# A change to a kernel

A Trainium2 kernel in Tile. Each change is traced through the code before it is run; then its result is given, and at the end why.

## The inputs

From the reference program:

~~~python
kernel_name = 'mk_adaln_d1_jaxref_r2_28e614'
~~~

The reference program's inputs, by name, type and shape:

~~~text
L0_attn_u: float32 [4, 1024, 2048]
L0_attn_Lambda_ri: float32 [64, 2]
L0_attn_p_ri: float32 [64, 2]
L0_attn_q_ri: float32 [64, 2]
L0_attn_Vc_ri: float32 [64, 64, 2]
L0_attn_Ct_ri: float32 [1, 64, 2]
L0_attn_Bp: float32 [64, 1]
L0_attn_D: float32 [1]
L0_attn_log_step: float32 [1]
L0_ffn_W: float32 [2048, 2048]
L0_ffn_bias: float32 [2048]
L0_ffn_A: float32 [16, 16, 2048]
L0_ffn_Bf: float32 [16, 2048, 16]
L0_ffn_coeffs: float32 [16]
L0_ffn_scales: float32 [16]
L0_c: float32 [4, 2048]
L0_wmod: float32 [2048, 12288]
~~~

## The kernel

This version passes the check below. Parts that the changes do not touch are left out, as marked.

~~~python
from contextlib import ExitStack
import ml_dtypes
import numpy as np
import concourse.bass as bass
import concourse.tile as tile
from concourse import mybir, bass_isa
from concourse.bass import ds
from concourse.masks import make_identity
from concourse._compat import with_exitstack
F32 = mybir.dt.float32
F16 = mybir.dt.float16
BF16 = mybir.dt.bfloat16
I32 = mybir.dt.int32
AF = mybir.ActivationFunctionType
ALU = mybir.AluOpType
AX = mybir.AxisListType
MUL, ADD, SUB = ALU.mult, ALU.add, ALU.subtract
PSUM = bass.MemoryType.PSUM
DRAM = bass.MemoryType.DRAM
RED = bass_isa.ReduceOp
P = 128
D = 2048
NB = 4
NC = D // P
HC = NC // 2
NU = 16
LNMAX = 46.0
FP_TOP = 4096.0
class Net:
    def __init__(self, ctx, tc, io):
        self.ctx, self.tc, self.nc, self.io = ctx, tc, tc.nc, io
        self.cst = ctx.enter_context(tc.tile_pool(name="cst", bufs=1))
        self.dram = ctx.enter_context(tc.tile_pool(name="scr", bufs=1, space=DRAM))
        self.acc = ctx.enter_context(tc.tile_pool(name="acc", bufs=ACC, space=PSUM))
        self.tps = ctx.enter_context(tc.tile_pool(name="tps", bufs=TPS, space=PSUM))
        self.mps = ctx.enter_context(tc.tile_pool(name="mps", bufs=1, space=PSUM))
    def const(self, name, shape, dt=F32):
        return self.cst.tile(shape, dt, tag=name, name=name)
    def pow2(self, pool, m, n, name, top=FP_TOP):
        v = self.nc.vector
        s = pool.tile([P, n], F32, tag=name + "_s", name=name + "_s")
        inv = pool.tile([P, n], F32, tag=name + "_i", name=name + "_i")
        v.tensor_scalar(inv, m, 1e-18, None, ALU.max)
        v.tensor_scalar(inv.bitcast(I32), inv.bitcast(I32), 0x7F800000, None, ALU.bitwise_and)
        v.tensor_scalar(inv, inv, 1.0 / top, None, MUL)
        v.reciprocal(s, inv)
        return s, inv
    def allmax(self, pool, m, n, name):
        r = pool.tile([P, n], F32, tag=name + "_r", name=name + "_r")
        self.nc.gpsimd.partition_all_reduce(r, m, P, RED.absmax)
        return r
    def rstd(self, pool, var, out, n, name, scale=1.0):
        v = self.nc.vector
        ve = pool.tile([P, n], F32, tag=name + "_v", name=name + "_v")
        t = pool.tile([P, n], F32, tag=name + "_t", name=name + "_t")
        v.tensor_scalar(ve, var, 0.25 * scale, 0.25e-5, MUL, ADD)
        self.nc.scalar.activation(t, ve, AF.Sqrt)
        v.reciprocal(out, t)
        v.scalar_tensor_tensor(t, ve, out, t, MUL, ADD)
        v.reciprocal(out, t)
    def s4(self, pool):
        nc, io = self.nc, self.io
        v = nc.vector
        tt, tsc, stt = v.tensor_tensor, v.tensor_scalar, v.scalar_tensor_tensor
        def T(shape, name, dt=F32):
            return pool.tile(shape, dt, tag=name, name=name)
# ... lines 67 to 70 left out
        cs = T([3, 2, D], "s4cs", BF16)
        nc.scalar.dma_start(out=cs, in_=io["t_cs"])
        one = T([3, P], "s4one", BF16)
        v.memset(one, 1.0)
        tab = T([P, 800], "s4tab")
        nc.scalar.dma_start(out=tab, in_=io["t_tab"])
        csk = tab[:, 0:32].rearrange("p (c k) -> p c k", c=2)
        tw = tab[:, 32:544].rearrange("p (c k n) -> p c k n", c=2, k=16)
        dft = tab[:, 544:800].rearrange("p (c k) -> p c k", c=2)
# ... lines 80 to 92 left out
        ts2 = T([P, 1], "s4ts")
# ... lines 94 to 96 left out
        for c in range(2):
            tt(vb[:, c, :], vc[:, :, c], bp, MUL)
        v.tensor_reduce(bq, vb, AX.X, ADD)
        coef = T([P, 8], "s4coef")
        t8 = T([P, 8], "s4t8")
        lo, hi = slice(0, 64), slice(64, 128)
        lam, pv, qv, ct = (vec[:, i, :] for i in range(4))
        for i, (x, y) in enumerate(((ct, bq), (ct, pv), (qv, bq), (qv, pv))):
            re, im = t8[:, 2 * i : 2 * i + 1], t8[:, 2 * i + 1 : 2 * i + 2]
            tt(re, x[:, 0:1], y[:, 0:1], MUL)
            stt(re, x[:, 1:2], y[:, 1:2], re, MUL, ADD)
            tt(im, x[:, 1:2], y[:, 0:1], MUL)
            stt(im, x[:, 0:1], y[:, 1:2], im, MUL, SUB)
        t8v = t8.rearrange("p (v c) -> p v c", c=2)
        cov = coef.rearrange("p (v c) -> p v c", c=2)
        v.tensor_copy(coef[lo], t8[lo])
        tsc(cov[hi, :, 0], t8v[hi, :, 1], -1.0, None, MUL)
        v.tensor_copy(cov[hi, :, 1], t8v[hi, :, 0])
        nl = T([P, 2], "s4nl")
        tsc(nl, lam, -1.0, None, MUL)
        fa = T([P, 2], "s4fa")
        v.tensor_copy(fa[lo, 0:1], nl[lo, 0:1])
        v.tensor_copy(fa[hi, 0:1], lam[hi, 1:2])
        v.memset(fa[lo, 1:2], 0.0)
        tsc(fa[hi, 1:2], ts2[hi], -1.0, None, MUL)
        rp = self.tps.tile([P, 16, 8], F32, tag="t", name="s4rp")
        w = 512
        cps = {}
        def table(c0):
            cps[c0] = [self.acc.tile([P, w], F32, tag="a", name="s4cs") for _ in range(2)]
            for i, ps in enumerate(cps[c0]):
                nc.tensor.matmul(ps, one, cs[:, i, ds(c0, w)], start=True, stop=True)
        yield
        table(0)
        table(w)
        for c0 in range(0, D, w):
            if c0 >= 2 * w:
                table(c0)
            cc, sc = cps[c0]
            wi = pool.tile([P, w], F32, tag="s4wi", name="s4wi", bufs=2)
            wr = pool.tile([P, w], F32, tag="s4wr", name="s4wr", bufs=2)
            nu = pool.tile([P, w], F32, tag="s4nu", name="s4nu", bufs=2)
            tsc(wi, sc, ts2, None, MUL)
            stt(wi, cc, nl[:, 1:2], wi, MUL, ADD)
            nc.scalar.activation(wr, cc, AF.Square, scale=nl[:, 0:1])
            tsc(nu, sc, fa[:, 1:2], None, MUL)
            stt(nu, cc, fa[:, 0:1], nu, MUL, ADD)
            nc.scalar.activation(wi, wi, AF.Square)
            tt(wr, wr, wi, ADD)
            v.reciprocal(wr, wr)
            tt(nu, nu, wr, MUL)
            yield
            for c in range(w // P):
                g = c0 // P + c
                nc.tensor.matmul(
                    rp[:, g, :], nu[:, ds(P * c, P)], coef,
                    start=(g == 0), stop=(g == NC - 1), skip_group_check=True,
                )
        r = T([P, 8, 16], "s4R")
        v.tensor_copy(r.rearrange("p v k -> p k v"), rp)
        ck, sk = csk[:, 0, :], csk[:, 1, :]
        n16 = [0]
        def new():
            n16[0] += 1
            return T([P, 16], f"s4q{n16[0]}")
        def cmul(xr, xi, yr, yi, conj=False):
            zr, zm, t, u = new(), new(), new(), new()
            tt(zr, xr, yr, MUL)
            tt(t, xi, yi, MUL)
            tt(zr, zr, t, ADD if conj else SUB)
            tt(zm, xi, yr, MUL)
            tt(u, xr, yi, MUL)
            tt(zm, zm, u, SUB if conj else ADD)
            return zr, zm
# ... lines 171 to 186 left out
        def bc(x):
            return x.unsqueeze(1).to_broadcast([P, 16, 16])
# ... lines 189 to 196 left out
        kp = self.tps.tile([P, 16], F32, tag="t", name="s4kp")
# ... lines 198 to 200 left out
    def toeplitz(self, pool):
        nc, v = self.nc, self.nc.vector
        rev = pool.tile([P, P], F32, tag="rev", name="rev")
        nc.gpsimd.memset(rev, 0.0)
        nc.gpsimd.affine_select(
            out=rev, in_=rev, compare_op=ALU.not_equal, fill=1.0, base=1 - P, pattern=[[1, P]], channel_multiplier=1
        )
        kk = pool.tile([P, 16], F32, tag="kk", name="kk")
        yield from self.s4(pool)
        v.tensor_copy(kk, self.kp)
        dt = pool.tile([1, 1], F32, tag="dt", name="dt")
        nc.scalar.dma_start(out=dt, in_=self.io["D"].unsqueeze(0))
        v.tensor_tensor(kk[0:1, 0:1], kk[0:1, 0:1], dt, ADD)
        m = pool.tile([P, 1], F32, tag="km", name="km")
        v.tensor_reduce(m, kk, AX.X, ALU.max, apply_absolute_value=True)
        s, self.kinv = self.pow2(self.cst, self.allmax(pool, m, 1, "km"), 1, "ks")
        v.tensor_scalar(kk, kk, s, None, MUL)
        kd = self.dram.tile([P + D], F32, tag="kd", name="kd")
        z = pool.tile([1, P], F32, tag="kz", name="kz")
        v.memset(z, 0.0)
        nc.scalar.dma_start(out=kd[0:P].unsqueeze(0), in_=z)
        nc.scalar.dma_start(out=kd[P:].rearrange("(a b) -> a b", b=16), in_=kk)
        kb = pool.tile([P, D], F32, tag="kb", name="kb")
        src = bass.AP(tensor=kd.tensor, offset=kd.offset + 1, ap=[[1, P], [1, D]])
        nc.scalar.dma_start(out=kb, in_=src)
        yield
        for q in range(4):
            ps = self.acc.tile([P, 512], F32, tag="a", name="kbps")
            nc.tensor.matmul(ps, rev, kb[:, ds(512 * q, 512)], start=True, stop=True)
            (v.tensor_copy if q % 2 else nc.scalar.copy)(kb[:, ds(512 * q, 512)], ps)
        kv = kb.rearrange("p (m e t) -> p m e t", e=2, t=P)
        ev, od = kv[:, :, 0, :], kv[:, :, 1, :]
        self.kf = []
        for f in range(3):
            hi = self.kpool.tile([P, HC * P], F16, tag=f"kh{f}", name=f"kh{f}")
            lo = self.kpool.tile([P, HC * P], F16, tag=f"kl{f}", name=f"kl{f}")
            h3, l3 = (x.rearrange("p (m t) -> p m t", t=P) for x in (hi, lo))
            if f == 0:
                src = ev
            else:
                src = pool.tile([P, HC, P], F32, tag="kdif", name="kdif")
                if f == 1:
                    v.tensor_scalar(src[:, 0:1], ev[:, 0:1], -1.0, None, MUL)
                    v.tensor_tensor(src[:, 1:], od[:, 0 : HC - 1], ev[:, 1:], SUB)
                else:
                    v.tensor_tensor(src, od, ev, SUB)
            v.tensor_copy(h3, src)
            v.tensor_tensor(l3, src, h3, SUB)
            self.kf.append((hi, lo))
        yield
    def prep_mod(self, pool):
        nc, v = self.nc, self.nc.vector
        self.small = pool.tile([P, 265], F32, tag="small", name="small")
        nc.sync.dma_start(out=self.small, in_=self.io["small"])
        c = self.small[:, 201:265].rearrange("p (b j) -> p b j", j=16)
        th = pool.tile([P, NB, 16], F32, tag="mth", name="mth")
        nc.scalar.activation(th, c, AF.Tanh, scale=0.5)
        v.tensor_scalar(th, th, 0.5, 0.5, MUL, ADD)
        v.tensor_tensor(th, th, c, MUL)
        self.sct = pool.tile([P, 16, 8, NB], F32, tag="sct", name="sct")
        v.tensor_copy(
            self.sct.rearrange("p j r b -> p r b j"),
            th.unsqueeze(1).to_broadcast([P, 8, NB, 16]),
        )
    def mod_begin(self):
        self.modps = self.mps.tile([P, 512], F32, tag="m", name="modps")
    def mod_load(self, pool, sec, j):
        w = pool.tile([P, D], F32, tag="wm", name="wm")
        src = self.io["wmod"].rearrange("(p j) n -> p j n", j=16)
        self.nc.sync.dma_start(out=w, in_=src[:, j, ds(sec * D, D)])
        return w
    def mod_mm(self, w, j):
        for g in range(4):
            self.last = self.nc.tensor.matmul(
                self.modps[32 * g : 32 * g + 32, :],
                self.sct[:, j].rearrange("p r b -> p (r b)"),
                w[:, ds(512 * g, 512)],
                start=(j == 0), stop=(j == 15), skip_group_check=True,
            )
    def mod_column(self, pool, home, name, plus_one):
        nc, v = self.nc, self.nc.vector
        row = pool.tile([P, 512], F32, tag="mg0", name="mrow")
        nc.scalar.copy(row, self.modps)
        ps = self.tps.tile([P, 4, P], F32, tag="t", name="mtp")
        for c in range(4):
            nc.tensor.transpose(ps[:, c, :], row[:, ds(P * c, P)], self.ident)
        col = home.tile([P, NC, NB], F32, tag=name, name=name)
        src = ps.rearrange("p c (q r) -> p q c r", r=32)[:, :, :, 0:NB]
        dst = col.rearrange("p (q c) b -> p q c b", c=4)
        v.tensor_scalar(dst, src, plus_one, None, ADD)
        return col
    def mod_gate(self, pool, name, bias=None):
        nc, v = self.nc, self.nc.vector
        g = pool.tile([P, 512], F32, tag="mg0", name="mg0")
        v.tensor_copy(g, self.modps)
        m = pool.tile([P, 512], F32, tag="mg1", name="mg1")
        nc.scalar.activation(m, g, AF.Abs)
        v.tensor_scalar(m, m, 0.25, None, ALU.max)
        v.tensor_scalar(g, g, 0.0, 2.0, ALU.is_ge, MUL)
        v.scalar_tensor_tensor(g, g, 1.0, m, SUB, MUL)
        outs = [g]
        if bias is not None:
            bt = pool.tile([P, 512], F32, tag="mg2", name="mg2")
            for q in range(4):
                nc.sync.dma_start(out=bt[32 * q : 32 * q + 32], in_=bias[ds(512 * q, 512)].partition_broadcast(32))
            v.tensor_tensor(bt, bt, g, MUL)
            outs.append(bt)
        res = []
        for i, t in enumerate(outs):
            dr = self.dram.tile([NB, D], F32, tag=f"{name}{i}", name=f"{name}{i}")
            for q in range(4):
                nc.scalar.dma_start(out=dr[:, ds(512 * q, 512)], in_=t[32 * q : 32 * q + NB])
            res.append(dr)
        return g, res
    def fold_scale(self, pool, mul, add, name, winv=None):
# ... lines 316 to 319 left out
        b = pool.tile([P, 2, NB], F32, tag="fsb", name="fsb")
        for i, t in enumerate((mul, add)):
            v.tensor_reduce(b[:, i, :], t.rearrange("p c b -> p b c"), AX.X, ALU.max, apply_absolute_value=True)
        m = pool.tile([P, NB], F32, tag="fsm", name="fsm")
        v.scalar_tensor_tensor(m, b[:, 0, :], LNMAX, b[:, 1, :], MUL, ADD)
        s, inv = self.pow2(self.cst, self.allmax(pool, m, NB, name), NB, name)
        for t in (mul, add):
            v.tensor_tensor(t, t, s.unsqueeze(1).to_broadcast([P, NC, NB]), MUL)
        return inv
    def prep_lora(self, pool, tmp):
        nc, v, io = self.nc, self.nc.vector, self.io
        ws = pool.tile([P, 2, 2], F32, tag="lws", name="lws")
        for i, n in enumerate(("coeffs", "scales")):
            x = io[n]
            for k in range(2):
                src = bass.AP(tensor=x.tensor, offset=x.offset + 8 * k, ap=[[1, 8], [0, 16], [1, 1]])
                nc.sync.dma_start(out=ws[:, i, k : k + 1], in_=src)
        a = tmp.tile([P, 2, D], F32, tag="we", name="la")
        nc.sync.dma_start(out=a, in_=io["A"].rearrange("c p k h d -> p c k (h d)"))
        am = pool.tile([P, 2], F32, tag="lam", name="lam")
        av = a.rearrange("p k d -> p (k d)").rearrange("p (c k d) -> p k c d", c=HC, k=2)
        for k in range(2):
            nc.scalar.activation(av[:, k], av[:, k], AF.Square, accum_out=am[:, k : k + 1])
        nc.scalar.activation(am, am, AF.Sqrt)
        sa, ia = self.pow2(pool, am, 2, "lsa")
        wt = pool.tile([P, 2], F32, tag="lwt", name="lwt")
        v.tensor_tensor(wt, ws[:, 0, :], ws[:, 1, :], MUL)
        v.tensor_tensor(wt, wt, ia, MUL)
        self.lsa = sa
        b = tmp.tile([P, 2, D], F32, tag="we", name="lb")
        nc.sync.dma_start(out=b, in_=io["BfT"].rearrange("(k p) o -> p k o", p=P))
        b4 = pool.tile([P, 4], F32, tag="lb4", name="lb4")
        for k in range(2):
            nc.scalar.activation(b[:, k], b[:, k], AF.Copy, scale=wt[:, k : k + 1])
            for h in range(2):
                j = tmp.tile([P, 1024], F32, tag="wct", name="lsq")
                i = 2 * k + h
                nc.scalar.activation(j, b[:, k, ds(1024 * h, 1024)], AF.Square, accum_out=b4[:, i : i + 1])
        bm = pool.tile([P, 1], F32, tag="lbm", name="lbm")
        v.tensor_reduce(bm, b4, AX.X, ADD)
        nc.scalar.activation(bm, bm, AF.Sqrt)
        sb, self.linv = self.pow2(self.cst, self.allmax(pool, bm, 1, "lbm"), 1, "lsb")
        self.bh = pool.tile([P, 2, D], F16, tag="lbh", name="lbh")
        self.bl = pool.tile([P, 2, D], F16, tag="lbl", name="lbl")
        for k in range(2):
            nc.scalar.activation(b[:, k], b[:, k], AF.Copy, scale=sb)
            nc.scalar.copy(self.bh[:, k], b[:, k])
            v.tensor_tensor(self.bl[:, k], b[:, k], self.bh[:, k], SUB)
        self.winv = self.const("winv", [P, NC])
        self.wcd = self.dram.tile([2, 7, P, HC, 2, 512], F16, tag="wcd", name="wcd")
    def merge(self, pool, tmp, c):
        nc, v = self.nc, self.nc.vector
        lf = tmp.tile([P, 2, 2, P], F32, tag="laf", name="laf")
        nc.sync.dma_start(out=lf, in_=self.io["A"][c])
        la = tmp.tile([P, 2, 2, 2, P], F16, tag="lac", name="lac")
# ... lines 375 to 378 left out
        we = tmp.tile([P, 2, D], F32, tag="we", name="we")
        for h in range(2):
            nc.sync.dma_start(out=we[:, h], in_=self.io["WT"][ds(P * (c + HC * h), P), :])
        for h in range(2):
            for q in range(4):
                ps = self.acc.tile([P, 512], F32, tag="a", name="lps")
# ... lines 385 to 392 left out
        m = pool.tile([P, 4], F32, tag="wem", name="wem")
        for h in range(2):
            for q in range(2):
                j = tmp.tile([P, 1024], F32, tag="wct", name="wsq")
                i = 2 * h + q
                nc.scalar.activation(j, we[:, h, ds(1024 * q, 1024)], AF.Square, accum_out=m[:, i : i + 1])
        mm = pool.tile([P, 1], F32, tag="wmm", name="wmm")
        v.tensor_reduce(mm, m, AX.X, ADD)
        nc.scalar.activation(mm, mm, AF.Sqrt)
        s, inv = self.pow2(pool, mm, 1, "wes")
# ... lines 403 to 410 left out
        def put(i, t):
            hl = tmp.tile([P, 2, 2, 512], F16, tag="wch", name="wch", bufs=2)
            tv = t.rearrange("p (q n) -> p q n", n=512)
            nc.scalar.copy(hl[:, :, 0, :], tv)
            v.tensor_tensor(hl[:, :, 1, :], tv, hl[:, :, 0, :], SUB)
            STQ(nc).dma_start(out=self.wcd[:, i, :, c].rearrange("q p h n -> p q h n"), in_=hl)
# ... lines 417 to 420 left out
        t1 = tmp.tile([P, 1024], F32, tag="wct", name="wct")
# ... lines 422 to 433 left out
    def stats(self, pl, x, tag):
        v = self.nc.vector
        st = pl["sm"].tile([P, 4, 6], F32, tag="st" + tag, name="st" + tag)
        for q in range(4):
            v.bn_stats(st[:, q], x[:, ds(512 * q, 512)])
        mv = pl["sm"].tile([P, 2], F32, tag="mv" + tag, name="mv" + tag)
        v.bn_aggr(mv, st)
        rs = pl["sm"].tile([P, 1], F32, tag="rs" + tag, name="rs" + tag)
        self.rstd(pl["sm"], mv[:, 1:2], rs, 1, "r" + tag)
        if tag in ACTNORM:
            mb = pl["sm"].tile([P, 1], F32, tag="mb" + tag, name="mb" + tag)
            v.scalar_tensor_tensor(mb, mv[:, 0:1], -1.0, rs, MUL, MUL)
            return mb, rs
        return mv, rs
    def normalize(self, pl, x, st, tag):
        n = pl["n"].tile([P, D], F32, tag="n", name="n" + tag)
        m, rs = st
        if tag in ACTNORM:
            self.nc.scalar.activation(n, x, AF.Identity, bias=m, scale=rs)
        else:
            self.nc.vector.tensor_scalar(n, x, m[:, 0:1], rs, SUB, MUL)
        return n
    def conv_load(self, pl, r):
        x = pl["x"].tile([P, D], F32, tag=f"x{r % 4}", name="x")
        self.nc.sync.dma_start(out=x, in_=self.io["x"][ds(P * r, P), :])
        return x
    def conv_prep(self, pl, r, x, st, out):
        nc, v = self.nc, self.nc.vector
        b = r // 8
        n = self.normalize(pl, x, st, "1")
        yield
        hc = [pl["h"].tile([P, NC, P], F16, tag=f"hc{x}", name=f"hc{x}") for x in range(2)]
        hs = [pl["h"].tile([P, HC, P], F16, tag=f"hs{x}", name=f"hs{x}") for x in range(2)]
        out[r] = hc, hs
        for c0 in range(0, NC, 4):
            tp = self.tps.tile([P, 4, P], F32, tag="t", name="tp")
            t = pl["t"].tile([P, 4, P], F32, tag="t", name="t")
            for k in range(4):
                nc.tensor.transpose(tp[:, k], n[:, ds(P * (c0 + k), P)], self.ident)
            for k in range(4):
                c = c0 + k
                nc.scalar.activation(
                    t[:, k], tp[:, k], AF.Identity,
                    bias=self.sa[:, c, b : b + 1], scale=self.ca[:, c, b : b + 1],
                )
            tv = t.rearrange("p (i e) n -> p i e n", e=2)
            sm = pl["t"].tile([P, 2, P], F32, tag="sm", name="sm")
            v.tensor_tensor(sm, tv[:, :, 0, :], tv[:, :, 1, :], ADD)
            for (hi, lo), src, sl in ((hc, t, slice(c0, c0 + 4)), (hs, sm, slice(c0 // 2, c0 // 2 + 2))):
                nc.scalar.copy(hi[:, sl], src)
                v.tensor_tensor(lo[:, sl], src, hi[:, sl], SUB)
            yield
    def conv_mm(self, pl, hs, x, tick, early):
        nc, v = self.nc, self.nc.vector
        hc, hs = hs
        y = pl["y"].tile([P, D], F32, tag="y", name="y")
        yv = y.rearrange("p (j e t) -> p j e t", e=2, t=P)
        if not early:
            gv = self.gat.rearrange("p (j e t) -> p j e t", e=2, t=P)
        sums = pl["sm"].tile([P, 2], F32, tag="sums", name="sums")
        def family(ps, f, q, first):
            pf = ps.rearrange("p j t -> p (j t)")
            last = 4 * q + 3
            for i in range(last + 1):
                o = P * max(0, i - 4 * q)
                k0 = P * max(0, 4 * q - i)
                for x, z in ((0, 0), (0, 1), (1, 0)):
                    h = hs[x][:, i] if f == 0 else hc[x][:, 2 * i + 2 - f]
                    nc.tensor.matmul(
                        pf[:, o:512], h, self.kf[f][z][:, ds(k0, 512 - o)],
                        start=first, stop=(i == last and (x, z) == (1, 0)), skip_group_check=True,
                    )
                    first = False
                if i == 3 and q == 1:
                    tick()
        for q in range(2):
            jj = slice(4 * q, 4 * q + 4)
            pa = self.acc.tile([P, 4, P], F32, tag="a", name="ya")
            family(pa, 0, q, True)
            qs = pl["t"].tile([P, 4, P], F32, tag="qs", name="qs")
            nc.scalar.copy(qs, pa)
            tick()
            pb = self.acc.tile([P, 4, P], F32, tag="a", name="yb")
            family(pb, 2, q, True)
            v.tensor_tensor(yv[:, jj, 1, :], pb, qs, ADD)
            if not early:
                v.tensor_tensor(yv[:, jj, 1, :], yv[:, jj, 1, :], gv[:, jj, 1, :], MUL)
            tick()
            family(pa, 1, q, False)
            sl = ds(1024 * q, 1024)
            if early:
                nc.scalar.copy(yv[:, jj, 0, :], pa)
            else:
                v.tensor_tensor(yv[:, jj, 0, :], pa, gv[:, jj, 0, :], MUL)
                v.scalar_tensor_tensor(y[:, sl], y[:, sl], 1.0, x[:, sl], MUL, ADD, accum_out=sums[:, q : q + 1])
            tick()
        return y, sums
    def conv_late(self, x, y, sums):
        v = self.nc.vector
        for q in range(2):
            sl = ds(1024 * q, 1024)
            v.tensor_tensor(y[:, sl], y[:, sl], self.gat[:, sl], MUL)
            v.scalar_tensor_tensor(y[:, sl], y[:, sl], 1.0, x[:, sl], MUL, ADD, accum_out=sums[:, q : q + 1])
    def conv_post(self, pl, r, x, y, sums):
        nc, v = self.nc, self.nc.vector
        STQ(nc).dma_start(out=self.x1d[r], in_=y)
        mn = pl["sm"].tile([P, 1], F32, tag="mn", name="mn")
        v.tensor_scalar(mn, sums[:, 0:1], sums[:, 1:2], -1.0 / D, ADD, MUL)
        sq = pl["sm"].tile([P, 1], F32, tag="sq", name="sq")
        nc.scalar.activation(x, y, AF.Square, bias=mn, accum_out=sq)
        rs = self.ln2[:, r, 1:2]
        self.rstd(pl["sm"], sq, rs, 1, "r2", 1.0 / D)
        v.tensor_tensor(self.ln2[:, r, 0:1], mn, rs, MUL)
    def gate_tile(self, pool, b):
        nc, v = self.nc, self.nc.vector
        t = pool.tile([P, D], F32, tag="gat", name="gat")
        s = self.hinv[:, b : b + 1]
        if b == 0:
            for q in range(4):
                ps = self.tps.tile([P, 512], F32, tag="t", name="gps")
                row = self.ident[:, 32 * q + b : 32 * q + b + 1].to_broadcast([P, P])
                nc.tensor.matmul(ps, row, self.gas, start=True, stop=True)
                v.tensor_scalar(t[:, ds(512 * q, 512)], ps, s, self.kinv, MUL, MUL)
        else:
            nc.sync.dma_start(out=t, in_=self.gad[b].partition_broadcast(P))
            v.tensor_scalar(t, t, s, self.kinv, MUL, MUL)
        return t
    def left(self, pl, u, res):
        nc, v = self.nc, self.nc.vector
        b = u // 4
        xs = []
        for r in range(2):
            x = pl["x2"].tile([P, D], F32, tag=f"x2{r}", name="x2")
# ... lines 567 to 572 left out
        t = pl["t"].tile([P, NC, 2, P], F32, tag="t", name="gt")
        for c0 in range(0, NC, 2):
            tp = self.tps.tile([P, 2, 2, P], F32, tag="t", name="tp2")
# ... lines 576 to 586 left out
        def put(i, s):
            hl = pl["l"].tile([P, HC, 2, P], F16, tag="l", name="lf")
            nc.scalar.copy(hl[:, :, 0, :], s)
            v.tensor_tensor(hl[:, :, 1, :], s, hl[:, :, 0, :], SUB)
            STQ(nc).dma_start(out=self.lfd[u, i], in_=hl)
            res[i] = hl
        put(0, a11)
        s = pl["s"].tile([P, HC, P], F32, tag="s", name="s")
# ... lines 595 to 605 left out
    def left_load(self, pl, u, i):
        hl = pl["l"].tile([P, HC, 2, P], F16, tag="l", name="lf")
        self.nc.sync.dma_start(out=hl, in_=self.lfd[u, i])
        return hl
    def left_again(self, pl, u):
        return {i: self.left_load(pl, u, i) for i in ORDER}
    def ffn_unit(self, pl, u, q, lf, wc, tick):
        nc, v = self.nc, self.nc.vector
        ps = {}
        def prod(i, name):
            first = name not in ps
            if first:
                ps[name] = self.acc.tile([P, 512], F32, tag="a", name="f" + name)
            n = 0
            for k in range(HC):
                for x, y in ((0, 0), (0, 1), (1, 0)):
                    nc.tensor.matmul(
                        ps[name], lf[i][:, k, x, :], wc[i][k // 4][:, k % 4, y, :],
                        start=(first and n == 0), stop=(n == 3 * HC - 1), skip_group_check=True,
                    )
                    n += 1
        def copy(name, tag):
            t = pl["e"].tile([P, 512], F32, tag=tag, name=tag)
            nc.scalar.copy(t, ps[name])
            return t
        def at(x, r, h):
            return x[ds(P * r, P), ds(1024 * h + 512 * q, 512)]
        xs = {}
        for r, h in ((0, 0), (1, 1), (0, 1), (1, 0)):
            x = pl["o"].tile([P, 512], F32, tag="o", name="xo")
# ... lines 636 to 638 left out
        def finish(r, h, cv, t):
            x = xs[r, h]
            v.tensor_tensor(t, cv, self.gbt[:, h], MUL)
            v.tensor_tensor(x, x, t, ADD)
            STQ(nc).dma_start(out=at(self.io["out"][ds(256 * u, 256), :], r, h), in_=x)
        prod(0, "X")
        p1 = copy("X", "p1")
# ... lines 646 to 653 left out
        finish(0, 0, ps["X"], pl["e"].tile([P, 512], F32, tag="p7", name="fin"))
# ... lines 655 to 670 left out
ORDER = (0, 4, 5, 1, 6, 2, 3)
ACTNORM = ""
MR = 2
ACC, TPS = 5, 2
PLAN = ("PNSL", "NL", "NSL", "NTL", "SL", "SL", "SL", "SL", "FSL", "SSL")
LPLAN = ("LL", "LL", "LL", "LL", "L", "0", "")
R0 = 3
WM, WMS = 3, 3
X0 = (21, 27)
LEFT0 = 30
KT = (0, 5, 8, 11, 14, 18, 27)
def STQ(nc):
    return nc.sync
def NTQ(nc):
    return nc.sync
@with_exitstack
def net(ctx: ExitStack, tc: tile.TileContext, io):
    nc = tc.nc
    k = Net(ctx, tc, io)
    k.ident = k.const("ident", [P, P])
    make_identity(nc, k.ident)
    k.x1d = k.dram.tile([32, P, D], F32, tag="x1d", name="x1d")
    k.ln2 = k.const("ln2", [P, 32, 2])
    k.lfd = k.dram.tile([NU, 7, P, HC, 2, P], F16, tag="lfd", name="lfd")
    def pool(stack, name, bufs, side="left"):
        return stack.enter_context(tc.tile_pool(name=name, bufs=bufs, side=side, reuse_waits="tile"))
    left, right, p2 = ExitStack(), ExitStack(), ExitStack()
    pl = {}
    wmp = pool(right, "wm", WM, "right")
    msm = pool(right, "msm", 1, "right")
    pl["x"] = pool(p2, "p1x", 1)
    k.kpool = pool(left, "kt", 1)
    k.prep_mod(msm)
    def section(sec, pools):
        for q in range(16):
            if q == 0:
                k.mod_begin()
            k.mod_mm(k.mod_load(pools[q % len(pools)], sec, q), q)
            yield
        if sec == 0:
            k.sa = k.mod_column(msm, k.kpool, "sa", 0.0)
            k.hinv = k.fold_scale(msm, k.ca, k.sa, "fs1")
        elif sec == 1:
            k.ca = k.mod_column(msm, k.kpool, "ca", 1.0)
        elif sec == 2:
            k.gas, (k.gad,) = k.mod_gate(msm, "gad")
        elif sec == 4:
            k.cb = k.mod_column(msm, k.cst, "cb", 1.0)
        elif sec == 3:
            k.sb = k.mod_column(msm, k.cst, "sb", 0.0)
        else:
            _, k.gbd = k.mod_gate(msm, "gbd", io["bias"])
        yield
    for name in ("lora", "mrg"):
        pl[name] = pool(right, "p1" + name, 1, "right")
    def merges():
        k.prep_lora(pl["lora"], pl["mrg"])
        yield
        for c in range(HC):
            yield from k.merge(pl["lora"], pl["mrg"], c)
    mer = merges()
    def take(g, n):
        for _ in range(n):
            next(g, None)
    pl["sm"] = pool(left, "p1sm", 4)
    st = ExitStack()
    toe = k.toeplitz(pool(st, "st", 1))
    wms = pool(st, "wms", WMS)
    with tc.high_priority():
        take(toe, 1)
    xs, hs = {}, {}
    sts = {}
    n = 0
    for sec in (1, 0):
        for _ in section(sec, (wms, wmp)):
            if n in KT:
                with tc.issue_after(k.last.ins), tc.high_priority():
                    take(toe, 1)
            if n in X0:
                r = X0.index(n)
                xs[r] = k.conv_load(pl, r)
                sts[r] = k.stats(pl, xs[r], "1")
            n += 1
    xs[2] = k.conv_load(pl, 2)
    st.close()
    for name, bufs in (("h", 2), ("n", 1), ("t", 2), ("y", 2), ("g", 1)):
        pl[name] = pool(left, "p1" + name, bufs)
    def rest():
        mods = (x for sec in (4, 3, 5) for x in section(sec, (wmp,)))
        n = 0
        for _ in mer:
            yield
            n += 1
            if n % MR == 0:
                next(mods, None)
                yield
        for _ in mods:
            yield
        k.ginv = k.fold_scale(msm, k.cb, k.sb, "fs2", k.winv)
        yield
# ... lines 771 to 773 left out
    XW = {ORDER[1]: (0, 1), ORDER[2]: (2, 3)}
    def load_w(q, i):
        wc[i] = []
        for j in range(2):
            if i in XW:
                w = pl["x"].tile([P, D], F32, tag=f"x{XW[i][j]}", name=f"w{i}").bitcast(F16)
            else:
                w = pr["w" if i == ORDER[0] else "v"].tile([P, 2 * D], F16, tag=f"w{i}{j}", name=f"w{i}")
            wv = w.rearrange("p (k y n) -> p k y n", k=4, y=2)
            nc.sync.dma_start(out=wv, in_=k.wcd[q, i][:, 4 * j : 4 * j + 4])
            wc[i].append(wv)
    def early():
        right.close()
        for name, bufs in (("w", 1), ("l", 8), ("t", 1), ("s", 1), ("x2", 1)):
            pr[name] = pool(p2, "p2" + name, bufs, "right")
        load_w(0, ORDER[0])
    def next_left(u):
        if u >= NU:
            return iter(())
        lf[u] = {}
        return k.left(pr, u, lf[u])
    def step():
        if r >= R0 and "w" not in pr and next(fill, 0) == 0:
            early()
    def prep(r):
        return k.conv_prep(pl, r, xs[r], sts.pop(r), hs)
    def load(r):
        xs[r] = k.conv_load(pl, r)
    def stats(r):
        sts[r] = k.stats(pl, xs[r], "1")
    sec = section(2, (wmp,))
    take(prep(0), 9)
    take(prep(1), 9)
    stats(2)
    take(sec, 16)
    load(3)
    ys = {0: k.conv_mm(pl, hs.pop(0), xs[0], lambda: None, True)}
    take(prep(2), 9)
    stats(3)
    ys[1] = k.conv_mm(pl, hs.pop(1), xs[1], lambda: None, True)
    nxt = prep(3)
    take(nxt, 1)
    take(sec, 1)
    k.gat = k.gate_tile(pl["g"], 0)
    for r in range(2):
        k.conv_late(xs[r], *ys[r])
        k.conv_post(pl, r, xs.pop(r), *ys[r])
    post = None
    for r in range(2, 32):
        if r + 2 < 32:
            load(r + 2)
        if r % 8 == 0:
            k.gat = k.gate_tile(pl["g"], r // 8)
# ... lines 827 to 834 left out
        def tick():
            for a in next(plan):
                if a == "S":
                    step()
                elif a == "P" and post:
                    k.conv_post(pl, *post)
                elif a == "L" and r >= LEFT0:
                    take(lgen, 1)
                elif a == "N":
                    take(nxt, 1)
                elif a == "T" and r + 2 < 32:
                    stats(r + 2)
                elif a == "F" and r + 2 < 32:
                    follow.append(prep(r + 2))
                    take(follow[0], 1)
# ... lines 850 to 853 left out
        nxt = follow[0] if follow else iter(())
# ... lines 855 to 861 left out
    for q in range(2):
# ... lines 863 to 867 left out
        for u in range(NU):
            b = u // 4
            if u % 4 == 0:
                ts_ = []
                for i in range(2):
                    t = pr["g"].tile([P, 2, 512], F32, tag=f"gb{i}", name=f"gb{i}")
# ... lines 874 to 879 left out
            def tick():
                if q == 1:
                    return
                for a in next(plan):
                    if a == "0":
                        gens[0] = next_left(u + 2)
                    take(gens[0], 1)
# ... lines 887 to 891 left out
def tables():
    n = D
    kv = np.arange(n)
    cs = np.stack([np.cos(np.pi * kv / n), np.sin(np.pi * kv / n)]).astype(np.float32)
    parts = []
    for _ in range(3):
        parts.append(cs.astype(ml_dtypes.bfloat16))
        cs = cs - parts[-1].astype(np.float32)
    k1 = np.arange(P)[:, None]
    kk = k1 + P * np.arange(16)[None]
    csk = np.stack([np.cos(np.pi * kk / n), np.sin(np.pi * kk / n)], 1)
    ph = 2 * np.pi * (kk[:, None, :] * np.arange(16)[None, :, None] % n) / n
    tw = np.stack([np.cos(ph), np.sin(ph)], 1)
    a = 2 * np.pi * ((k1 * np.arange(P)[None]) % P) / P
    dft = np.stack([np.cos(a), -np.sin(a)], 1) / n
    tab = np.concatenate([t.reshape(P, -1) for t in (csk, tw, dft)], 1).astype(np.float32)
    return dict(t_cs=np.stack(parts), t_tab=tab)
def layout(inputs):
    g = {n.removeprefix("L0_attn_").removeprefix("L0_ffn_").removeprefix("L0_"): np.asarray(a) for n, a in inputs.items()}
    r = {n: g[n] for n in ("D", "bias", "A", "coeffs", "scales", "wmod")}
    half = [g[n].reshape(64, -1) for n in ("Lambda_ri", "p_ri", "q_ri", "Ct_ri", "Vc_ri")]
    both = np.tile(np.concatenate(half, 1), (2, 1))
    rows = [np.broadcast_to(g[n].reshape(1, -1), (P, g[n].size)) for n in ("Bp", "log_step")]
    r["small"] = np.concatenate([both, *rows, g["c"].reshape(NB, P, 16).transpose(1, 0, 2).reshape(P, -1)], 1)
    r["x"] = g["u"].reshape(-1, D)
    r["WT"] = g["W"].T
    r["A"] = g["A"].reshape(2, P, 2, HC, P).transpose(3, 1, 0, 2, 4)
    r["BfT"] = g["Bf"].transpose(0, 2, 1).reshape(-1, D)
    r.update(tables())
    return {n: np.ascontiguousarray(a) for n, a in r.items()}
def kernel(**inputs):
# ... lines 923 to 925 left out
    arrays, io = {}, {}
    for name, a in layout(inputs).items():
        arrays[f"in_{name}"] = a
        io[name] = nc.dram_tensor(f"in_{name}", a.shape, mybir.dt.from_np(a.dtype), kind="ExternalInput").ap()
    io["out"] = nc.dram_tensor("out_0", (NB * 1024, D), F32, kind="ExternalOutput").ap()
# ... lines 931 to 935 left out
~~~

## The check

Each version is built for the chip and then run in the instruction-level simulator with its race detector on. The run must end, and the outputs must be finite and agree with the reference within bounds. A version can fail by a data race, a semaphore race, a deadlock, NaN or inf, wrong values, a read of memory that it has not written, or a refusal by the build. The simulator fills memory that was never written with NaN and refuses most reads of bytes that still belong to an earlier tile. Tile gives a tile its slot at its first write; tiles of one tag take their slots in the order in which the code first writes them, while other ready work may be reordered; a deadlock over slots is found when the kernel is built.

## Change 1, to the kernel above

~~~diff
--- before.py
+++ after.py
@@ -68,10 +68,10 @@
         vec = sm[:, 0:8].rearrange("p (i c) -> p i c", c=2)
         vc = sm[:, 8:136].rearrange("p (n c) -> p n c", c=2)
         bp, ls = sm[:, 136:200], sm[:, 200:201]
-        cs = T([3, 2, D], "s4cs", BF16)
-        nc.scalar.dma_start(out=cs, in_=io["t_cs"])
-        one = T([3, P], "s4one", BF16)
-        v.memset(one, 1.0)
+        ct = T([6, D + P], "s4cs", BF16)
+        nc.scalar.dma_start(out=ct, in_=io["t_cs"])
+        cs = ct[:, 0:D].rearrange("p (i n) -> p i n", i=2)
+        one = ct[:, D:]
         tab = T([P, 800], "s4tab")
         nc.scalar.dma_start(out=tab, in_=io["t_tab"])
         csk = tab[:, 0:32].rearrange("p (c k) -> p c k", c=2)
@@ -97,61 +97,54 @@
         for c in range(2):
             tt(vb[:, c, :], vc[:, :, c], bp, MUL)
         v.tensor_reduce(bq, vb, AX.X, ADD)
-        coef = T([P, 8], "s4coef")
-        t8 = T([P, 8], "s4t8")
-        lo, hi = slice(0, 64), slice(64, 128)
+        cr = T([P, 8], "s4cr")
+        ci = T([P, 8], "s4ci")
         lam, pv, qv, ct = (vec[:, i, :] for i in range(4))
         for i, (x, y) in enumerate(((ct, bq), (ct, pv), (qv, bq), (qv, pv))):
-            re, im = t8[:, 2 * i : 2 * i + 1], t8[:, 2 * i + 1 : 2 * i + 2]
+            re, im = cr[:, 2 * i : 2 * i + 1], cr[:, 2 * i + 1 : 2 * i + 2]
             tt(re, x[:, 0:1], y[:, 0:1], MUL)
             stt(re, x[:, 1:2], y[:, 1:2], re, MUL, ADD)
             tt(im, x[:, 1:2], y[:, 0:1], MUL)
             stt(im, x[:, 0:1], y[:, 1:2], im, MUL, SUB)
-        t8v = t8.rearrange("p (v c) -> p v c", c=2)
-        cov = coef.rearrange("p (v c) -> p v c", c=2)
-        v.tensor_copy(coef[lo], t8[lo])
-        tsc(cov[hi, :, 0], t8v[hi, :, 1], -1.0, None, MUL)
-        v.tensor_copy(cov[hi, :, 1], t8v[hi, :, 0])
+        crv = cr.rearrange("p (v c) -> p v c", c=2)
+        civ = ci.rearrange("p (v c) -> p v c", c=2)
+        v.tensor_copy(civ[:, :, 0], crv[:, :, 1])
+        tsc(civ[:, :, 1], crv[:, :, 0], -1.0, None, MUL)
         nl = T([P, 2], "s4nl")
         tsc(nl, lam, -1.0, None, MUL)
-        fa = T([P, 2], "s4fa")
-        v.tensor_copy(fa[lo, 0:1], nl[lo, 0:1])
-        v.tensor_copy(fa[hi, 0:1], lam[hi, 1:2])
-        v.memset(fa[lo, 1:2], 0.0)
-        tsc(fa[hi, 1:2], ts2[hi], -1.0, None, MUL)
         rp = self.tps.tile([P, 16, 8], F32, tag="t", name="s4rp")
         w = 512
-        cps = {}
-        def table(c0):
-            cps[c0] = [self.acc.tile([P, w], F32, tag="a", name="s4cs") for _ in range(2)]
-            for i, ps in enumerate(cps[c0]):
-                nc.tensor.matmul(ps, one, cs[:, i, ds(c0, w)], start=True, stop=True)
-        yield
-        table(0)
-        table(w)
-        for c0 in range(0, D, w):
-            if c0 >= 2 * w:
-                table(c0)
-            cc, sc = cps[c0]
-            wi = pool.tile([P, w], F32, tag="s4wi", name="s4wi", bufs=2)
-            wr = pool.tile([P, w], F32, tag="s4wr", name="s4wr", bufs=2)
-            nu = pool.tile([P, w], F32, tag="s4nu", name="s4nu", bufs=2)
-            tsc(wi, sc, ts2, None, MUL)
-            stt(wi, cc, nl[:, 1:2], wi, MUL, ADD)
-            nc.scalar.activation(wr, cc, AF.Square, scale=nl[:, 0:1])
-            tsc(nu, sc, fa[:, 1:2], None, MUL)
-            stt(nu, cc, fa[:, 0:1], nu, MUL, ADD)
-            nc.scalar.activation(wi, wi, AF.Square)
-            tt(wr, wr, wi, ADD)
-            v.reciprocal(wr, wr)
-            tt(nu, nu, wr, MUL)
+        yield
+        cps = [[self.acc.tile([P, w], F32, tag="a", name="s4cs") for _ in range(2)] for _ in range(2)]
+        for n in range(2):
+            for i, ps in enumerate(cps[n]):
+                nc.tensor.matmul(ps, one, cs[:, i, ds(n * w, w)], start=True, stop=True)
+        def tiles(name):
+            return [pool.tile([P, w], F32, tag=name, name=name, bufs=2) for _ in range(2)]
+        wi, wr = tiles("s4wi"), tiles("s4wr")
+        wq = pool.tile([P, 2, w], F32, tag="kdif", name="s4wq")
+        wq = [wq[:, n] for n in range(2)]
+        for n, (cc, sc) in enumerate(cps):
+            tsc(wi[n], sc, ts2, None, MUL)
+            stt(wi[n], cc, nl[:, 1:2], wi[n], MUL, ADD)
+            nc.scalar.activation(wr[n], cc, AF.Square, scale=nl[:, 0:1])
+            nc.scalar.activation(wq[n], wi[n], AF.Square)
+        for n, (cc, sc) in enumerate(cps):
+            tt(wq[n], wr[n], wq[n], ADD)
+            v.reciprocal(wq[n], wq[n])
+            stt(wr[n], cc, nl[:, 0:1], wq[n], MUL, MUL)
+            tt(wi[n], wi[n], wq[n], MUL)
             yield
-            for c in range(w // P):
-                g = c0 // P + c
-                nc.tensor.matmul(
-                    rp[:, g, :], nu[:, ds(P * c, P)], coef,
-                    start=(g == 0), stop=(g == NC - 1), skip_group_check=True,
-                )
+            for h in range(2):
+                hp = slice(64 * h, 64 * h + 64)
+                for c in range(w // P):
+                    g = 8 * h + 4 * n + c
+                    for i, (x, y) in enumerate(((wr[n], cr), (wi[n], ci))):
+                        nc.tensor.matmul(
+                            rp[:, g, :], x[hp, ds(P * c, P)], y[hp],
+                            start=(n, h, c, i) == (0, 0, 0, 0), stop=(n, h, c, i) == (1, 1, 3, 1),
+                            skip_group_check=True,
+                        )
         r = T([P, 8, 16], "s4R")
         v.tensor_copy(r.rearrange("p v k -> p k v"), rp)
         ck, sk = csk[:, 0, :], csk[:, 1, :]
@@ -223,6 +216,7 @@
         kb = pool.tile([P, D], F32, tag="kb", name="kb")
         src = bass.AP(tensor=kd.tensor, offset=kd.offset + 1, ap=[[1, P], [1, D]])
         nc.scalar.dma_start(out=kb, in_=src)
+        self.kb = kb
         yield
         for q in range(4):
             ps = self.acc.tile([P, 512], F32, tag="a", name="kbps")
@@ -230,15 +224,16 @@
             (v.tensor_copy if q % 2 else nc.scalar.copy)(kb[:, ds(512 * q, 512)], ps)
         kv = kb.rearrange("p (m e t) -> p m e t", e=2, t=P)
         ev, od = kv[:, :, 0, :], kv[:, :, 1, :]
-        self.kf = []
-        for f in range(3):
+        self.kf = {}
+        for f in (0, 2, 1):
             hi = self.kpool.tile([P, HC * P], F16, tag=f"kh{f}", name=f"kh{f}")
             lo = self.kpool.tile([P, HC * P], F16, tag=f"kl{f}", name=f"kl{f}")
             h3, l3 = (x.rearrange("p (m t) -> p m t", t=P) for x in (hi, lo))
             if f == 0:
                 src = ev
             else:
-                src = pool.tile([P, HC, P], F32, tag="kdif", name="kdif")
+                src = pool.tile([P, 2, 512], F32, tag="kdif", name="kdif")
+                src = src.rearrange("p a (c t) -> p (a c) t", t=P)
                 if f == 1:
                     v.tensor_scalar(src[:, 0:1], ev[:, 0:1], -1.0, None, MUL)
                     v.tensor_tensor(src[:, 1:], od[:, 0 : HC - 1], ev[:, 1:], SUB)
@@ -246,7 +241,7 @@
                     v.tensor_tensor(src, od, ev, SUB)
             v.tensor_copy(h3, src)
             v.tensor_tensor(l3, src, h3, SUB)
-            self.kf.append((hi, lo))
+            self.kf[f] = hi, lo
         yield
     def prep_mod(self, pool):
         nc, v = self.nc, self.nc.vector
@@ -322,10 +317,42 @@
             v.tensor_reduce(b[:, i, :], t.rearrange("p c b -> p b c"), AX.X, ALU.max, apply_absolute_value=True)
         m = pool.tile([P, NB], F32, tag="fsm", name="fsm")
         v.scalar_tensor_tensor(m, b[:, 0, :], LNMAX, b[:, 1, :], MUL, ADD)
-        s, inv = self.pow2(self.cst, self.allmax(pool, m, NB, name), NB, name)
+        self.hs, inv = s, _ = self.pow2(self.cst, self.allmax(pool, m, NB, name), NB, name)
         for t in (mul, add):
             v.tensor_tensor(t, t, s.unsqueeze(1).to_broadcast([P, NC, NB]), MUL)
         return inv
+    def early_scale(self, pool):
+        v = self.nc.vector
+        m = pool.tile([P, 1], F32, tag="esm", name="esm")
+        v.tensor_reduce(m, self.ca[:, :, 0], AX.X, ALU.max, apply_absolute_value=True)
+        v.tensor_scalar(m, m, LNMAX, None, MUL)
+        self.es, self.einv = self.pow2(self.cst, self.allmax(pool, m, 1, "es"), 1, "es")
+        self.cae = self.kpool.tile([P, NC], F32, tag="cae", name="cae")
+        v.tensor_scalar(self.cae, self.ca[:, :, 0], self.es, None, MUL)
+    def shift_conv(self, pool):
+        nc, v = self.nc, self.nc.vector
+        sa = pool.tile([P, NC], F32, tag="sae", name="sae")
+        v.tensor_scalar(sa, self.sa[:, :, 0], self.es, None, MUL)
+        ps = self.tps.tile([P, NC], F32, tag="t", name="gsp")
+        for m in range(NC):
+            nc.tensor.matmul(
+                ps[:, m:NC], self.kb[:, ds(P * m, P)], sa[:, 0 : NC - m],
+                start=(m == 0), stop=(m == NC - 1), skip_group_check=True,
+            )
+        self.gsc = self.kpool.tile([P, NC], F32, tag="gsc", name="gsc")
+        v.tensor_copy(self.gsc, ps)
+    def shift_add(self, ys):
+        nc, v = self.nc, self.nc.vector
+        for q in range(4):
+            ps = self.tps.tile([P, 4, P], F32, tag="t", name="gsb")
+            for c in range(4):
+                nc.tensor.matmul(
+                    ps[:, c], self.gsc[:, 4 * q + c : 4 * q + c + 1].to_broadcast([P, P]), self.ident,
+                    start=(c == 0), stop=(c == 3), skip_group_check=True,
+                )
+            for y in ys:
+                sl = ds(512 * q, 512)
+                v.tensor_tensor(y[:, sl], y[:, sl], ps.rearrange("p c t -> p (c t)"), ADD)
     def prep_lora(self, pool, tmp):
         nc, v, io = self.nc, self.nc.vector, self.io
         ws = pool.tile([P, 2, 2], F32, tag="lws", name="lws")
@@ -457,7 +484,7 @@
         x = pl["x"].tile([P, D], F32, tag=f"x{r % 4}", name="x")
         self.nc.sync.dma_start(out=x, in_=self.io["x"][ds(P * r, P), :])
         return x
-    def conv_prep(self, pl, r, x, st, out):
+    def conv_prep(self, pl, r, x, st, out, shift=True):
         nc, v = self.nc, self.nc.vector
         b = r // 8
         n = self.normalize(pl, x, st, "1")
@@ -472,10 +499,13 @@
                 nc.tensor.transpose(tp[:, k], n[:, ds(P * (c0 + k), P)], self.ident)
             for k in range(4):
                 c = c0 + k
-                nc.scalar.activation(
-                    t[:, k], tp[:, k], AF.Identity,
-                    bias=self.sa[:, c, b : b + 1], scale=self.ca[:, c, b : b + 1],
-                )
+                if shift:
+                    nc.scalar.activation(
+                        t[:, k], tp[:, k], AF.Identity,
+                        bias=self.sa[:, c, b : b + 1], scale=self.ca[:, c, b : b + 1],
+                    )
+                else:
+                    nc.scalar.activation(t[:, k], tp[:, k], AF.Copy, scale=self.cae[:, c : c + 1])
             tv = t.rearrange("p (i e) n -> p i e n", e=2)
             sm = pl["t"].tile([P, 2, P], F32, tag="sm", name="sm")
             v.tensor_tensor(sm, tv[:, :, 0, :], tv[:, :, 1, :], ADD)
@@ -528,11 +558,11 @@
                 v.scalar_tensor_tensor(y[:, sl], y[:, sl], 1.0, x[:, sl], MUL, ADD, accum_out=sums[:, q : q + 1])
             tick()
         return y, sums
-    def conv_late(self, x, y, sums):
+    def conv_late(self, x, y, sums, ratio):
         v = self.nc.vector
         for q in range(2):
             sl = ds(1024 * q, 1024)
-            v.tensor_tensor(y[:, sl], y[:, sl], self.gat[:, sl], MUL)
+            v.scalar_tensor_tensor(y[:, sl], y[:, sl], ratio, self.gat[:, sl], MUL, MUL)
             v.scalar_tensor_tensor(y[:, sl], y[:, sl], 1.0, x[:, sl], MUL, ADD, accum_out=sums[:, q : q + 1])
     def conv_post(self, pl, r, x, y, sums):
         nc, v = self.nc, self.nc.vector
@@ -675,10 +705,11 @@
 PLAN = ("PNSL", "NL", "NSL", "NTL", "SL", "SL", "SL", "SL", "FSL", "SSL")
 LPLAN = ("LL", "LL", "LL", "LL", "L", "0", "")
 R0 = 3
-WM, WMS = 3, 3
-X0 = (21, 27)
+WM, WMS = 3, 2
+EARLY = 3
+X0 = (11, 15)
 LEFT0 = 30
-KT = (0, 5, 8, 11, 14, 18, 27)
+KT = (0, 5, 7, 11)
 def STQ(nc):
     return nc.sync
 def NTQ(nc):
@@ -721,8 +752,6 @@
         else:
             _, k.gbd = k.mod_gate(msm, "gbd", io["bias"])
         yield
-    for name in ("lora", "mrg"):
-        pl[name] = pool(right, "p1" + name, 1, "right")
     def merges():
         k.prep_lora(pl["lora"], pl["mrg"])
         yield
@@ -733,28 +762,46 @@
         for _ in range(n):
             next(g, None)
     pl["sm"] = pool(left, "p1sm", 4)
+    for name, bufs in (("h", 2), ("n", 1), ("t", 2), ("y", EARLY), ("g", 1)):
+        pl[name] = pool(left, "p1" + name, bufs)
     st = ExitStack()
-    toe = k.toeplitz(pool(st, "st", 1))
-    wms = pool(st, "wms", WMS)
+    toe = k.toeplitz(pool(st, "st", 1, "right"))
+    wms = pool(st, "wms", WMS, "right")
     with tc.high_priority():
         take(toe, 1)
-    xs, hs = {}, {}
-    sts = {}
+    xs, hs, sts, ys = {}, {}, {}, {}
+    def prep(r, shift=True):
+        return k.conv_prep(pl, r, xs[r], sts.pop(r), hs, shift)
+    def load(r):
+        xs[r] = k.conv_load(pl, r)
+    def stats(r):
+        sts[r] = k.stats(pl, xs[r], "1")
     n = 0
-    for sec in (1, 0):
-        for _ in section(sec, (wms, wmp)):
-            if n in KT:
-                with tc.issue_after(k.last.ins), tc.high_priority():
-                    take(toe, 1)
-            if n in X0:
-                r = X0.index(n)
-                xs[r] = k.conv_load(pl, r)
-                sts[r] = k.stats(pl, xs[r], "1")
-            n += 1
-    xs[2] = k.conv_load(pl, 2)
+    for _ in section(1, (wms, wmp)):
+        if n in KT:
+            with tc.issue_after(k.last.ins), tc.high_priority():
+                take(toe, 1)
+        if n in X0:
+            load(X0.index(n))
+        n += 1
+    k.early_scale(msm)
+    sec = section(0, (wms, wmp))
+    for r in range(2):
+        stats(r)
+        take(prep(r, False), 9)
+    take(sec, 2)
+    take(toe, 2)
+    def row():
+        take(sec, 1)
+    for r in range(2):
+        ys[r] = k.conv_mm(pl, hs.pop(r), xs[r], row, True)
+        load(r + 2)
+    take(sec, 17)
+    k.shift_conv(msm)
+    k.shift_add([ys[r][0] for r in range(2)])
     st.close()
-    for name, bufs in (("h", 2), ("n", 1), ("t", 2), ("y", 2), ("g", 1)):
-        pl[name] = pool(left, "p1" + name, bufs)
+    for name in ("lora", "mrg"):
+        pl[name] = pool(right, "p1" + name, 1, "right")
     def rest():
         mods = (x for sec in (4, 3, 5) for x in section(sec, (wmp,)))
         n = 0
@@ -795,32 +842,28 @@
     def step():
         if r >= R0 and "w" not in pr and next(fill, 0) == 0:
             early()
-    def prep(r):
-        return k.conv_prep(pl, r, xs[r], sts.pop(r), hs)
-    def load(r):
-        xs[r] = k.conv_load(pl, r)
-    def stats(r):
-        sts[r] = k.stats(pl, xs[r], "1")
     sec = section(2, (wmp,))
-    take(prep(0), 9)
-    take(prep(1), 9)
-    stats(2)
-    take(sec, 16)
-    load(3)
-    ys = {0: k.conv_mm(pl, hs.pop(0), xs[0], lambda: None, True)}
+    for r in range(2, EARLY + 1):
+        stats(r)
     take(prep(2), 9)
-    stats(3)
-    ys[1] = k.conv_mm(pl, hs.pop(1), xs[1], lambda: None, True)
+    ys[2] = k.conv_mm(pl, hs.pop(2), xs[2], row, True)
     nxt = prep(3)
+    take(nxt, 9)
+    take(sec, 17)
+    k.gat = k.gate_tile(pl["g"], 0)
+    ratio = k.kpool.tile([P, 1], F32, tag="rat", name="rat")
+    nc.vector.tensor_tensor(ratio, k.einv, k.hs[:, 0:1], MUL)
+    for r in range(EARLY):
+        k.conv_late(xs[r], *ys[r], ratio if r < 2 else 1.0)
+        k.conv_post(pl, r, xs.pop(r), *ys[r])
+        if r < 2:
+            load(r + 4)
+    stats(EARLY + 1)
+    nxt = prep(EARLY + 1)
     take(nxt, 1)
-    take(sec, 1)
-    k.gat = k.gate_tile(pl["g"], 0)
-    for r in range(2):
-        k.conv_late(xs[r], *ys[r])
-        k.conv_post(pl, r, xs.pop(r), *ys[r])
     post = None
-    for r in range(2, 32):
-        if r + 2 < 32:
+    for r in range(EARLY, 32):
+        if EARLY + 2 < r + 2 < 32:
             load(r + 2)
         if r % 8 == 0:
             k.gat = k.gate_tile(pl["g"], r // 8)
@@ -897,6 +940,8 @@
     for _ in range(3):
         parts.append(cs.astype(ml_dtypes.bfloat16))
         cs = cs - parts[-1].astype(np.float32)
+    half = np.stack(parts).reshape(3, 2, 2, n // 2).transpose(2, 0, 1, 3).reshape(6, n)
+    t_cs = np.concatenate([half, np.repeat(np.repeat(np.eye(2), 3, 0), P // 2, 1).astype(half.dtype)], 1)
     k1 = np.arange(P)[:, None]
     kk = k1 + P * np.arange(16)[None]
     csk = np.stack([np.cos(np.pi * kk / n), np.sin(np.pi * kk / n)], 1)
@@ -905,7 +950,7 @@
     a = 2 * np.pi * ((k1 * np.arange(P)[None]) % P) / P
     dft = np.stack([np.cos(a), -np.sin(a)], 1) / n
     tab = np.concatenate([t.reshape(P, -1) for t in (csk, tw, dft)], 1).astype(np.float32)
-    return dict(t_cs=np.stack(parts), t_tab=tab)
+    return dict(t_cs=t_cs, t_tab=tab)
 def layout(inputs):
     g = {n.removeprefix("L0_attn_").removeprefix("L0_ffn_").removeprefix("L0_"): np.asarray(a) for n, a in inputs.items()}
     r = {n: g[n] for n in ("D", "bias", "A", "coeffs", "scales", "wmod")}
~~~

### Trace

1. The diff in order, no judgement.
 - s4 tables: `ct` becomes [6, 2176] BF16 and holds cos/sin halves plus a selector `one`.
 - s4 coefficients: `coef`, `t8`, `fa` become `cr`, `ci`.
 - s4 loop: two trips over four `acc` tiles; K=64 matmuls on partition halves into `rp`; `wq` borrows tag `kdif`.
 - toeplitz: keeps `self.kb`; `kf` is a dict filled in order 0, 2, 1.
 - fold_scale: stores `self.hs`.
 - New: `early_scale`, `shift_conv`, `shift_add`.
 - conv_prep gains `shift`; conv_late gains `ratio`.
 - Constants: WMS 2, EARLY 3, X0, KT.
 - net: `st`, `wms` go right, phase-1 pools open earlier, three early rows.
 - tables(): new `t_cs`.

2. Table layout. `reshape(3, 2, 2, n // 2).transpose(2, 0, 1, 3).reshape(6, n)` gives row 3*half+part and column 1024*i+k. `cs` is [6,2,1024]; `one` selects rows 0–2 for partitions 0–63 and rows 3–5 for 64–127. For n=1, h=1, c=3, column P*c lies at frequency 1024+512+384=1920, and g=8+4+3=15, with 128*15=1920. The first trip is g=0. Rebinding `ct` later leaves the views `cs` and `one` intact. The layout is right.

3. Coefficients. The old high half was (-im, re) against `lam_im*cc - ts2*sc`. Now `civ` is (im, -re) against `wi = ts2*sc + nl_im*cc`, the negative of the old factor. The product is equal. `wr` is squared, read into `wq`, then rewritten by `stt(wr[n], cc, nl[:, 0:1], wq[n], MUL, MUL)`, all through tracked tiles. `ci` is written in both columns before its read.

4. Does the split of `rp` collide? `x[hp, ...]` with h=0 starts at partition 0 and with h=1 at 64, so these are two row tiles into the one bank of `rp` (16*8*4 = 512 bytes). The Trainium skill's PSUM page says different row tiles must not access one bank at the same time and that software must keep them apart. Between h=0, c=3 and h=1, c=0 no wait appears; only TensorE order stands. `start` is set once, so the flags are sound. This is a real chip hazard; whether the check's detector reports it is not shown. It stays open as a possible fault.

5. Slots. Four `cps` tiles fit in ACC=5. `wi`, `wr` have two buffers each. `kdif` holds 4096 bytes in each use, one after the other. Old toeplitz takes were 1+7, new are 1+4+2; the two removed table trips account for two fewer yields, and any surplus call is absorbed by `next(g, None)`. The old count of eight matches 1+4+2 printed yields plus one in left-out lines, so the new need is six. `kf` is complete before conv_mm.

6. Early rows. `load(X0.index(n))` loads x0 and x1 at n=11 and 15. After section 1 `k.ca` exists and is unscaled, so `cae = ca*es`. `AF.Copy` with a [P,1] scale is the form used in prep_lora. x2 and x3 are loaded next; `load(r + 4)` takes x0, x1 after conv_post has popped them; at r=3 the guard `EARLY + 2 < r + 2` skips row 5, already loaded, and at r=4 row 6 is loaded. Three `y` buffers serve three early rows. No slot cycle appears here.

7. When does section 0 end? `take(sec, 2)` issues two rows. Each conv_mm ticks three times per q, plus three from `if i == 3 and q == 1`, so nine. Two calls give 18, and `take(sec, 17)` follows. All 16 rows and the tail have run before `k.shift_conv(msm)`. The tail is `k.sa = k.mod_column(...)` then `k.hinv = k.fold_scale(msm, k.ca, k.sa, "fs1")`.

8. What does `self.sa` hold at shift_conv? fold_scale ends with `v.tensor_tensor(t, t, s.unsqueeze(1)...)` for `t in (mul, add)`, and `add` is `k.sa`. So it holds sa*hs in place. The ordinary conv_prep agrees: it uses `self.sa` directly and the gate carries `hinv`. Part of fold_scale is left out, but the printed consumer requires that scaled form.

9. Follow the scales for rows 0 and 1. After conv_mm, y = K(es*ca*n). The late factor is `ratio = einv*hs`, and the gate holds `hinv*kinv`. Together these multiply by einv, so the addend must be K(es*sa). The code computes `v.tensor_scalar(sa, self.sa[:, :, 0], self.es, None, MUL)`, which is es*hs*sa. Nothing in `shift_conv`, `shift_add` or `conv_late` divides by hs again for that term alone. The shift term comes out hs times too large.

10. Is hs perhaps 1? `m = LNMAX*max|ca| + max|sa|`; with ca near 1 plus a modulation, m is at least about 46. pow2 keeps the power of two, 32 or 64 for such m, and s is 4096 over it: 128 or 64. It would be 1 only for m between 4096 and 8192. So the shift of batch 0's first 256 rows is amplified tens of times. Only a zero shift would hide it, and nothing printed makes wmod zero.

11. The rest of shift_conv. `kb` after the reversal has block m as [s, t]; `ps[:, m:NC]` sums blocks m over `sa[:, 0:NC-m]`; m=0 covers all 16 columns with start, m=15 writes column 15 only. `gsc` broadcast against the identity yields rows of features in order. `st.close()` follows the last read of `kb`. Only the scale is off. Row 2 uses `shift=True` and ratio 1.0 and is consistent.

12. `self.hs, inv = s, _ = ...` unpacks one tuple twice, and `fs2` overwrites `self.hs` only later, after `ratio` is formed. Pool totals cannot be formed because s4, merge and phase-2 lines are left out.

13. Weighing: the scale error is finite and met on every schedule, since section 0 always ends before shift_conv. The row-tile sharing of `rp` comes earlier but is a possible fault that depends on timing and on the detector. The forecast is wrong values in the first 256 rows, with a PSUM conflict as runner-up.

Verdict before the run: it gives wrong values (chance of passing: 7 in 100).

### Result

The version failed with a data race.

~~~text
PsumBankConflict: PSUM bank conflict (core 0): PE WRITE(s4rp_175) and the earlier PE WRITE(s4rp_175) both use PSUM bank 5, partitions 0-31, and nothing orders them: the earlier instruction is PE instruction #40 and engine PE is only synchronized with PE instructions through #12. PSUM collision: two Tensor Engine matmuls from different row tiles (stationary operands at SBUF partitions 0 and 64, tiling mode 64x128) write the same PSUM bank quadrant (partitions 0-127 and 0-127) without ordering. The PE array runs different row tiles of one tiling mode concurrently; on trn2 this is NRT error 1004 (PSUM_COLLISION) at 4 or more fp32 columns per matmul and silently wrong sums at 1-2 columns.
Prior Instruction I-245 :  PE Matmult out=[dt.float32@s4rp_175_set+24:[[128, 128], [1, 8]]] in=[dt.float32@s4ci_154_set:[[8, 64], [1, 8]], dt.float32@s4wi_191_set+384:[[512, 64], [1, 128]]] start_tensor_calc=False stop_tensor_calc=False tile_size=(64, 128) tile_position=(0, 0) 
Current Instruction I-246 :  PE Matmult out=[dt.float32@s4rp_175_set+64:[[128, 128], [1, 8]]] in=[dt.float32@s4cr_153_set+512:[[8, 64], [1, 8]], dt.float32@s4wr_193_set+32768:[[512, 64], [1, 128]]] start_tensor_calc=False stop_tensor_calc=False tile_size=(64, 128) tile_position=(64, 0) 
~~~

## Trying a fix

Step 4 found it: I-245 writes bank 5 from row tile (0, 0), I-246 from (64, 0), unordered after PE instruction #40. One PSUM tile per `h` cures it. Step 9's extra `hs` also needs `hinv`.

~~~diff
--- before.py
+++ after.py
@@ -113,5 +113,5 @@
         nl = T([P, 2], "s4nl")
         tsc(nl, lam, -1.0, None, MUL)
-        rp = self.tps.tile([P, 16, 8], F32, tag="t", name="s4rp")
+        rp = [self.tps.tile([P, 8, 8], F32, tag="t", name=f"s4rp{h}") for h in range(2)]
         w = 512
         yield
@@ -139,13 +139,15 @@
                 hp = slice(64 * h, 64 * h + 64)
                 for c in range(w // P):
-                    g = 8 * h + 4 * n + c
+                    g = 4 * n + c
                     for i, (x, y) in enumerate(((wr[n], cr), (wi[n], ci))):
                         nc.tensor.matmul(
-                            rp[:, g, :], x[hp, ds(P * c, P)], y[hp],
-                            start=(n, h, c, i) == (0, 0, 0, 0), stop=(n, h, c, i) == (1, 1, 3, 1),
+                            rp[h][:, g, :], x[hp, ds(P * c, P)], y[hp],
+                            start=(n, c, i) == (0, 0, 0), stop=(n, c, i) == (1, 3, 1),
                             skip_group_check=True,
                         )
         r = T([P, 8, 16], "s4R")
-        v.tensor_copy(r.rearrange("p v k -> p k v"), rp)
+        rk = r.rearrange("p v k -> p k v")
+        for h in range(2):
+            v.tensor_copy(rk[:, 8 * h : 8 * h + 8, :], rp[h])
         ck, sk = csk[:, 0, :], csk[:, 1, :]
         n16 = [0]
@@ -333,5 +335,5 @@
         nc, v = self.nc, self.nc.vector
         sa = pool.tile([P, NC], F32, tag="sae", name="sae")
-        v.tensor_scalar(sa, self.sa[:, :, 0], self.es, None, MUL)
+        v.tensor_scalar(sa, self.sa[:, :, 0], self.es, self.hinv[:, 0:1], MUL, MUL)
         ps = self.tps.tile([P, NC], F32, tag="t", name="gsp")
         for m in range(NC):
~~~

Each row tile now has its own bank, with one `start` per bank, so no bank is shared. The two tiles take both `TPS` slots until the copies into `r`; the next printed user, `s4kp`, comes after them, so a slot cycle is unlikely. `hinv` exists before `shift_conv` and cancels `hs` exactly, as both are powers of two. Left-out lines and a further hidden fault remain the risk. Chance of passing: 82 in 100.

The patched version passed the check.

The run confirms that with one PSUM tile per `h` the row tiles no longer meet in a bank; it was not run on a chip. This cures the conflict and adds no wait between the halves. It gives up the spare `TPS` slot while both are live, and the single copy. That the check needs the `hinv` line is not shown, though the printed algebra calls for it.

## Why change 1 failed

The deciding rule is in the message and on the Trainium skill's PSUM page: different row tiles must not access one bank at the same time, and software has to prevent it. Disjoint columns do not help. Before the change, all 128 partitions of `nu` met `coef`, so there was one row tile. A chip would be harmed too: each matmul writes 8 columns, and the skill's measurement gives error 1004 from 4.

The trace in hindsight. Step 4 reached the pair, the bank and the missing wait, but left it as "a possible fault", and step 13 said it "depends on timing and on the detector". The missing order is fixed by the code: at each change from h=0 to h=1 only the TensorE queue stands between two row tiles. It should have ranked first, because these matmuls come before `shift_conv`.

Steps 9 and 10 named a second fault, an extra factor hs on the shift term. The printed algebra gives that factor, and the patched version cancels it with `hinv`. No printed run had the first fault mended and this line left alone, so the verdict of wrong values was not borne out. "Only a zero shift would hide it" also assumed the size of the shift and the check's bounds, neither of which is printed.

To carry over. When a change puts matmuls on different row tiles, for example by splitting a contraction into partition halves, check whether they write the same PSUM bank and quadrant with no wait between them; TensorE queue order and disjoint columns do not keep them apart.
